# A change to a kernel

A Trainium2 kernel in raw Bass. Each change is traced through the code before it is run; then its result is given, and at the end why.

## The inputs

From the reference program:

~~~python
kernel_name = 'mk_xattn_ffn_d4_seqx_r8_6f5333'
~~~

The reference program's inputs, by name, type and shape:

~~~text
x: float32 [64, 128, 128]
ctx_1024: float32 [64, 77, 128]
mask_BxS_ff1: float32 [64, 128]
mask_BxS2_ik0: int32 [64, 77]
mask_Bx1xSxS2_fk0: float32 [64, 1, 128, 77]
L0_xattn_Ws: float32 [128, 128]
L0_xattn_W: float32 [128, 128]
L0_xattn_w: float32 [128, 1]
L0_xattn_b: float32 [1, 128]
L0_xattn_Wcw: float32 [1, 128]
L0_xattn_bcw: float32 [1]
L0_xattn_Wcb: float32 [1, 128]
L0_xattn_bcb: float32 [1]
L0_ffn_gate_w: float32 [16, 128]
L0_ffn_w1: float32 [16, 128, 64]
L0_ffn_w3: float32 [16, 128, 64]
L0_ffn_w2: float32 [16, 64, 128]
L1_xattn_Wq: float32 [128, 128]
L1_xattn_bq: float32 [128]
L1_xattn_Wkv: float32 [128, 256]
L1_xattn_bkv: float32 [256]
L1_xattn_Wo: float32 [128, 128]
L1_xattn_bo: float32 [128]
L1_ffn_gate_w: float32 [8, 128]
L1_ffn_w1: float32 [8, 128, 128]
L1_ffn_b1: float32 [8, 128]
L1_ffn_w2: float32 [8, 128, 128]
L1_ffn_b2: float32 [8, 128]
L1_ffn_w3: float32 [8, 128, 128]
L1_ffn_b3: float32 [8, 128]
L1_ffn_sw1: float32 [256, 128]
L1_ffn_sw2: float32 [256, 128]
L1_ffn_sw3: float32 [128, 256]
L2_xattn_Wq: float32 [128, 128]
L2_xattn_bq: float32 [128]
L2_xattn_Wk: float32 [128, 128]
L2_xattn_bk: float32 [128]
L2_xattn_Wv: float32 [128, 128]
L2_xattn_bv: float32 [128]
L2_xattn_Wo: float32 [128, 128]
L2_xattn_bo: float32 [128]
L2_ffn_router_prob: float32 [4, 256, 4]
L2_ffn_norm_w: float32 [128]
L2_ffn_norm_b: float32 [128]
L2_ffn_q_w: float32 [128, 128]
L2_ffn_q_b: float32 [128]
L2_ffn_k_w: float32 [128, 128]
L2_ffn_k_b: float32 [128]
L2_ffn_v_w: float32 [128, 128]
L2_ffn_v_b: float32 [128]
L2_ffn_o_w: float32 [128, 128]
L2_ffn_o_b: float32 [128]
L3_xattn_Uq: float32 [128, 128]
L3_xattn_Vq: float32 [128, 128]
L3_xattn_bq: float32 [128]
L3_xattn_Uk: float32 [128, 128]
L3_xattn_Vk: float32 [128, 128]
L3_xattn_bk: float32 [128]
L3_xattn_Uv: float32 [128, 128]
L3_xattn_Vv: float32 [128, 128]
L3_xattn_bv: float32 [128]
L3_xattn_Uo: float32 [128, 128]
L3_xattn_Vo: float32 [128, 128]
L3_xattn_bo: float32 [128]
L3_ffn_router_w: float32 [128, 64]
L3_ffn_w1: float32 [64, 128, 128]
L3_ffn_w2: float32 [64, 64, 128]
~~~

## The kernel

This version passes the check below. Parts that the changes do not touch are left out, as marked.

~~~python
from contextlib import ExitStack
import concourse.bass as bass
from concourse import mybir
F32 = mybir.dt.float32
BF16 = mybir.dt.bfloat16
I32 = mybir.dt.int32
U32 = mybir.dt.uint32
ALU = mybir.AluOpType
ACT = mybir.ActivationFunctionType
AX = mybir.AxisListType.X
B = 64
S = 128
D = 128
C = 77
# ... lines 15 to 20 left out
def real(i, n=B):
    return not isinstance(i, int) or 0 <= i < n
def past(i, back):
    return not isinstance(i, int) or i >= back
def nth_part(i, p, per, back=0):
# ... lines 26 to 28 left out
def run_slots(eng, step, lead, tail, n=B, slots=2):
    first = 4
    last = first + (n - max(lead, 2) - first) // slots * slots
    for s in range(-lead, first):
        step(s, s % slots, s // 2)
    with eng.Fori(0, (last - first) // slots) as j:
        h = eng.snap(j * (slots // 2) + first // 2)
        s0 = eng.snap(2 * h)
        for v in range(slots):
            step(s0 + v, v, h + v // 2 if v > 1 else h)
    for s in range(last, n + tail):
        step(s, s % slots, s // 2)
# ... lines 41 to 43 left out
        self.done = {n: 0 for n in names}
        ctx.callback(self.give_back, nc)
    def nth(self, name, i, back=0, n=B):
        if isinstance(i, int):
            i = min(i - back, n - 1) + back
        return i + (self.done[name] + 1 - back)
# ... lines 50 to 52 left out
def bcast(ap, axis, n):
    a = ap.unsqueeze(axis)
    shape = list(a.shape)
    shape[axis] = n
    return a.broadcast_to(shape)
def norm_vector(dve, m):
# ... lines 59 to 61 left out
    dve.tensor_tensor(t[:, 0, :], mean_even, mean_odd, ALU.add)
    dve.tensor_tensor(t[:, 1, :], mean_even, mean_odd, ALU.subtract)
    dve.tensor_tensor(t[:, 2, :], var_even, var_odd, ALU.add).then_inc(m.s_norm_a, 1)
# ... lines 65 to 68 left out
    dve.tensor_scalar(t[:, 1, :], t[:, 3, :], 0.25, EPS, ALU.mult, ALU.add).then_inc(m.s_norm_a, 1)
    dve.wait_ge(m.s_norm_a, 4 * k + 3)
    dve.scalar_tensor_tensor(out=t[:, 0, :], in0=t[:, 2, :], scalar=1.0 / D, in1=t[:, 1, :],
                             op0=ALU.mult, op1=ALU.add).then_inc(m.s_norm_a, 1)
def norm_gpsimd(pool, m):
    pool.wait_ge(m.s_norm_a, 4 * m.norms + 4)
    pool.tensor_tensor(m.RSTD[:, 0:FIRST], m.norm_tmp[:, 0, 0:FIRST], m.MINUS_HALF[:, 0:FIRST], ALU.pow) \
        .then_inc(m.s_norm_b, 1)
# ... lines 77 to 87 stand in the diff
    sfree = "copied" if topk else "sfree"
    less_max = "T" if mask is not None or topk else "sfree"
    kv_base = m.ctx_loads
    mask_base = m.mask_loads
    q = m.at
    with ExitStack() as ctx:
        def sb(name, shape, dt=F32):
            return ctx.enter_context(nc.sbuf_tensor(f"a{k}_{name}", shape, dt))
        Wq, Wk, Wv, Wo = (sb(n, [D, D]) for n in ("Wq", "Wk", "Wv", "Wo"))
# ... lines 97 to 99 left out
        bk_heads = sb("bk_heads", [D, hpg])
        bv = sb("bv", [D, D])
        bo = sb("bo", [D, D])
        y = sb("y", [S, 2, D])
        yT = sb("yT", [D, 2, S])
        cT = sb("cT", [D, 2, C])
        qT = sb("qT", [D, 2, S])
        kblk = sb("kblk", [D, 2, hpg * keys])
        vaug = sb("vaug", [keys, slots, heads * 32])
# ... lines 109 to 115 stand in the diff
        if mask is not None:
            mk = sb("mk", [S, 2, C])
        if topk:
            r1 = sb("r1", [S, 2, heads * 8])
            r2 = sb("r2", [S, 2, heads * 8])
# ... lines 121 to 123 left out
        if inner is not None:
            nw = sb("nw", [D, 1])
            nb = sb("nb", [D, 1])
            y0 = sb("y0", [S, 2, D])
            in_stats = sb("in_stats", [S, 2, 6])
            in_mv = sb("in_mv", [S, 2, 2])
# ... lines 130 to 141 stand in the diff
            nload = [0]
            @block.sync
            def _(sp):
                def load(dst, src):
                    sp.dma_start(dst, src).then_inc(m.s_weights, 16)
# ... lines 147 to 151 left out
                else:
                    load(Wq[:, :], w.Wq)
                    load(Wk[:, :], w.Wk)
                    load(Wv[:, :], w.Wv)
                    load(Wo[:, :], w.Wo)
                load(bq[:, :], w.bq.unsqueeze(1))
                load(bk[:, :], w.bk.unsqueeze(1))
                load(bv[:, :], w.bv.partition_broadcast(D))
                load(bo[:, :], w.bo.partition_broadcast(D))
                if inner is not None:
# ... lines 162 to 165 left out
            def _(pool):
                norm_gpsimd(pool, m)
            @block.vector
            def _(dve):
                dve.memset(vaug[:, :, :], 0.0).then_inc(q["prep"], 1)
# ... lines 171 to 179 stand in the diff
                    dve.wait_ge(q["fold"], 1)
                    for n, W in enumerate((Wq, Wk, Wv, Wo)):
                        last = dve.tensor_copy(W[:, :], PS[:, 0, n * D:(n + 1) * D])
                    last.then_inc(q["prep"], 1)
# ... lines 184 to 195 left out
        def _(sp):
            def step(i, v, h):
                u = v % 2
                if context is not None:
                    if past(i, 2):
                        sp.wait_ge(q["proj"], q.nth("proj", i, 2))
                    sp.dma_start(cT[:, u, :], context[:, bass.ds(i, 1), :].rearrange("p a c -> p (a c)")) \
                        .then_inc(q[f"ctx{u}"], 16)
                if mask is not None:
                    if past(i, 2):
                        sp.wait_ge(q["sfree1"], q.nth("sfree1", i, 2))
                    sp.dma_start(mk[:, u, :], mask[:, bass.ds(i, 1), :].rearrange("p a c -> p (a c)")) \
                        .then_inc(q[f"mask{u}"], 16)
            if context is not None:
# ... lines 210 to 309 stand in the diff
            def copy_pv(i, u):
# ... lines 311 to 317 stand in the diff
                    if past(i, 2):
                        act.wait_ge(q["xT"], q.nth("xT", i, 2))
                    act.activation(xw[:, u, :], yT_ps, ACT.Identity, bias=nb[:, :], scale=nw[:, :]) \
                        .then_inc(q["yT"], 1)
                else:
                    if past(i, 2):
                        act.wait_ge(q["proj"], q.nth("proj", i, 2))
                    act.activation(yT[:, u, :], yT_ps, ACT.Copy).then_inc(q["yT"], 1)
            def probabilities(i, u, g):
                act.wait_ge(q[f"PT{g}"], q.nth(f"PT{g}", i))
# ... lines 328 to 343 stand in the diff
                for j in range(hpg):
                    last = act.activation(kblk[:, u, j * keys:(j + 1) * keys], kT_ps, ACT.Identity,
                                          bias=bk_heads[:, j:j + 1], scale=m.HEAD[dh][:, j:j + 1])
                last.then_inc(q["k_by_scalar"], 1)
# ... lines 348 to 356 stand in the diff
                act.wait_ge(q["OTps"], q.nth("OTps", i))
                if past(i, 2):
                    act.wait_ge(q["out"], q.nth("out", i, 2))
                act.activation(OT[:, u, :], OT_ps, ACT.Copy).then_inc(q["OT"], 1)
            def step(s, v, h):
                a = (v + 1) % 2
# ... lines 363 to 381 stand in the diff
            norm_gpsimd_rest(pool, m)
            def add_bias(i, u):
                pool.wait_ge(q["y"], q.nth("y", i))
                xi = m.X[:, bass.ds(i, 1), :].rearrange("p a d -> p (a d)")
                if inner is None:
                    pool.tensor_tensor(xi, xi, bo[:, :], ALU.add).then_inc(q["bias"], 1)
                else:
                    pool.tensor_tensor(y0[:, u, :], y0[:, u, :], bo[:, :], ALU.add).then_inc(q["y0"], 1)
                    pool.wait_ge(q["y0"], q.nth("y0", i))
                    pool.tensor_tensor(xi, xi, y0[:, u, :], ALU.add).then_inc(q["bias"], 1)
            def distances(i, u, half):
                t3 = T[:, u, :].rearrange("p (k h c) -> p k h c", k=2, c=keys)[:, half, :, :]
                m3 = mx[:, u, :].rearrange("p (k h) -> p k h", k=2)[:, half, :]
                pool.wait_ge(q[f"mx{half}"], q.nth(f"mx{half}", i))
                pool.tensor_tensor(t3, bcast(m3, 2, keys), t3, ALU.subtract).then_inc(q[f"distance{half}"], 1)
            def step(s, v, h):
                u, a = v % 2, (v + 1) % 2
                if inner is not None and real(s + 1):
                    pool.wait_ge(q["yT"], q.nth("yT", s + 1))
                    if past(s + 1, 2):
                        pool.wait_ge(q["proj"], q.nth("proj", s + 1, 2))
                    pool.tensor_tensor(yT[:, a, :], xw[:, a, :], m.WIDTH_FEATURES[:, :], ALU.mult) \
                        .then_inc(q["xT"], 1)
                if real(s):
                    if topk:
                        for half in range(2):
                            distances(s, u, half)
# ... lines 409 to 415 left out
        def _(dve):
            def pass_wait():
                dve.sem_inc(q["passed"], 1)
            def normalise(i, u):
                xi = m.X[:, bass.ds(i, 1), :].rearrange("p a d -> p (a d)")
                mean, rstd = m.MEAN[:, bass.ds(i, 1)], m.RSTD[:, bass.ds(i, 1)]
                if not isinstance(i, int):
                    dve.wait_ge(m.s_norm_b, 2 * m.norms + 2)
                if inner is None:
                    if past(i, 2):
                        dve.wait_ge(q["yTps"], q.nth("yTps", i, 2))
                    dve.tensor_scalar(y[:, u, :], xi, mean, rstd, ALU.subtract, ALU.mult).then_inc(q["y"], 1)
                    return
                if past(i, 2):
                    dve.wait_ge(q["bias"], q.nth("bias", i, 2))
                dve.tensor_scalar(y0[:, u, :], xi, mean, rstd, ALU.subtract, ALU.mult).then_inc(q["yraw"], 1)
                dve.wait_ge(q["yraw"], q.nth("yraw", i))
                dve.bn_stats(in_stats[:, u, :], y0[:, u, :]).then_inc(q["istat"], 1)
                dve.wait_ge(q["istat"], q.nth("istat", i))
                pass_wait()
                dve.bn_aggr(in_mv[:, u, :], in_stats[:, u, :]).then_inc(q["imv"], 1)
                dve.wait_ge(q["imv"], q.nth("imv", i))
                dve.tensor_scalar(in_var[:, u, :], in_mv[:, u, 1:2], EPS, None, ALU.add).then_inc(q["ivar"], 1)
            def normalise_inner(i, u):
                dve.wait_ge(q["irstd"], q.nth("irstd", i))
                if past(i, 2):
                    dve.wait_ge(q["yTps"], q.nth("yTps", i, 2))
# ... lines 443 to 462 stand in the diff
                t4 = T[:, u, :].rearrange("p (g a c) -> p g a c", a=hpg, c=keys)[:, banks, :, :]
                t3 = T[:, u, :].rearrange("p (k h c) -> p k h c", k=2, c=keys)[:, half, :, :]
                m4 = mx[:, u, :].rearrange("p (g a) -> p g a", a=hpg)[:, banks, :]
                m3 = mx[:, u, :].rearrange("p (k h) -> p k h", k=2)[:, half, :]
                if topk:
                    dve.wait_ge(q[f"copied{half}"], q.nth(f"copied{half}", i))
                    if past(i, 2):
# ... lines 470 to 478 stand in the diff
                    for g in range(2):
                        last = dve.scalar_tensor_tensor(
                            out=t4[:, g, :, :], in0=bcast(mk[:, u, :], 1, hpg), scalar=-1.0e9,
                            in1=raw[:, g, :, :], op0=ALU.mult, op1=ALU.add)
                    last.then_inc(q[f"sfree{half}"], 1)
                    dve.wait_ge(q[f"sfree{half}"], q.nth(f"sfree{half}", i))
                    dve.tensor_reduce(m3, t3, AX, ALU.max).then_inc(q[f"mx{half}"], 1)
                    dve.wait_ge(q[f"mx{half}"], q.nth(f"mx{half}", i))
                    dve.tensor_tensor(t3, t3, bcast(m3, 2, keys), ALU.subtract).then_inc(q[f"T{half}"], 1)
                    return
                dve.tensor_reduce(m4, raw, AX, ALU.max).then_inc(q[f"mx{half}"], 1)
                dve.wait_ge(q[f"mx{half}"], q.nth(f"mx{half}", i))
                dve.tensor_tensor(t4, raw, bcast(m4, 3, keys), ALU.subtract).then_inc(q[f"sfree{half}"], 1)
            def drop_eight(i, u):
                t3 = T[:, u, :].rearrange("p (h c) -> p h c", c=keys)
                for h in range(heads):
                    if h % (heads // 2) == 0:
                        half = h // (heads // 2)
                        dve.wait_ge(q[f"distance{half}"], q.nth(f"distance{half}", i))
# ... lines 498 to 502 left out
                for h in range(heads):
                    last = dve.match_replace(t3[:, h, :], r1[:, u, 8 * h:8 * h + 8], t3[:, h, :], FAR)
                last.then_inc(q["t1"], 1)
            def drop_rest(i, u):
                t3 = T[:, u, :].rearrange("p (h c) -> p h c", c=keys)
                rest = keys - topk - 8
                dve.wait_ge(q["t1"], q.nth("t1", i))
                pass_wait()
                for h in range(heads):
                    last = dve.max(r2[:, u, 8 * h:8 * h + 8], t3[:, h, :])
                last.then_inc(q["r2"], 1)
                dve.wait_ge(q["r2"], q.nth("r2", i))
                dve.memset(r2[:, u, :].rearrange("p (h e) -> p h e", e=8)[:, :, rest:8], FAR) \
                    .then_inc(q["r2cut"], 1)
                dve.wait_ge(q["r2cut"], q.nth("r2cut", i))
                pass_wait()
                for h in range(heads):
                    last = dve.match_replace(t3[:, h, :], r2[:, u, 8 * h:8 * h + 8], t3[:, h, :], FAR)
                    if h == heads // 2 - 1:
# ... lines 522 to 587 stand in the diff
        for n in used:
            q.done[n] += B
        if context is not None:
            m.ctx_loads += 16 * (B // 2)
        if mask is not None:
# ... lines 593 to 595 left out
def layer0_cross(nc, m, t):
    n = "L0_xattn_"
    CH = 4
    NCH = -(-C // CH)
# ... lines 600 to 602 left out
    with ExitStack() as ctx:
        def sb(name, shape, dt=F32):
            return ctx.enter_context(nc.sbuf_tensor(f"l0_{name}", shape, dt))
# ... lines 606 to 609 left out
        wide = sb("wide", [D, 64])
# ... lines 611 to 613 left out
        yT = sb("yT", [D, 2, S])
# ... lines 615 to 624 left out
        rec = sb("rec", [S, 2, 1])
# ... lines 626 to 634 left out
        PS = m.PS
# ... lines 636 to 671 left out
        def _(pe):
            def turn_y(i, u):
                pe.wait_ge(q["y"], q.nth("y", i))
                if past(i, 1):
                    pe.wait_ge(q["text"], q.nth("text", i, 1))
                pe.transpose(yT_ps, y[:, u, :], m.IDENT[:, :]).then_inc(q["yTps"], 1)
            def project(i, u):
                pe.wait_ge(q["yT"], q.nth("yT", i))
                pe.matmul(feat_ps, W[:, :], yT[:, u, :], start=True, stop=True)
                pe.matmul(text_ps, Ws[:, :], seq(ctxT, i), start=True, stop=True).then_inc(q["proj"], 1)
                if past(i, 2):
                    pe.wait_ge(q["sum2"], q.nth("sum2", i, 2))
                pe.matmul(PS[:, 1 + u, 0:S], W[:, :], yT[:, u, :], start=True, stop=True).then_inc(q["projd"], 1)
            def sum_rho(i, u, part):
# ... lines 686 to 690 left out
                for c in range(lo // CH, -(-hi // CH)):
                    j, r = c % 4, c // 4
                    cols = (min(C, CH * (c + 1)) - CH * c) * S
                    last = pe.matmul(PS[32 * j:32 * j + 32, 4 + u, 0:cols], wide[:, 32 - r:64 - r],
                                     H[:, u, CH * c * S:CH * c * S + cols], start=(r == 0),
                                     stop=(part == POOL_PART and c >= hi // CH - 4), tile_position=(0, 32 * j),
                                     skip_group_check=True)
# ... lines 698 to 794 left out
        def _(dve):
# ... lines 796 to 805 left out
            def mask_rho(i, u):
# ... lines 807 to 810 left out
                turned = PS[:, 6, :].rearrange("p (k j r) -> p r j k", k=4, j=4)[:, 0:NCH // 4, :, :]
# ... lines 812 to 865 left out
G = 4
NG = B // G
N = G * S
# ... lines 869 to 909 left out
        last = dve.max(r.top[:, u, 8 * g:8 * g + 8], ex[:, g, 0:E])
# ... lines 911 to 916 left out
        last = dve.match_replace(out[:, g, :], r.top[:, u, 8 * g:8 * g + 8], ex[:, g, :], -2.0)
# ... lines 918 to 954 left out
    r.mx, r.sum, r.rec = (sb(f"r_{name}", [S, 2, G]) for name in ("mx", "sum", "rec"))
# ... lines 956 to 961 left out
def front_tensor(pe, m, q, y, yT, gate, r, E):
    PS = m.PS
    def turn_y(i, u):
        pe.wait_ge(q["y"], q.nth("y", i))
        if past(i, 1):
            pe.wait_ge(q["partsTs"], q.nth("partsTs", i, 1))
        for g in range(G):
            last = pe.transpose(PS[:, 6, g * S:(g + 1) * S], y[:, u, g * D:(g + 1) * D], m.IDENT[:, :])
        last.then_inc(q["yTps"], 1)
# ... lines 971 to 986 left out
    PS = m.PS
# ... lines 988 to 1002 left out
def layer0_experts(nc, m, t):
    n = "L0_ffn_"
    E, K, NP = 16, 4, 8
    with ExitStack() as ctx:
        def sb(name, shape, dt=F32):
            return ctx.enter_context(nc.sbuf_tensor(f"e0_{name}", shape, dt))
# ... lines 1009 to 1011 left out
        y, yT = sb("y", [S, 2, N]), sb("yT", [D, 2, N])
# ... lines 1013 to 1018 left out
        PS = m.PS
# ... lines 1020 to 1040 left out
        def _(pe):
            turn_y, logits, turn_parts = front_tensor(pe, m, q, y, yT, gate, r, E)
# ... lines 1043 to 1143 left out
def layer1_experts(nc, m, t):
    n = "L1_ffn_"
    E, K = 8, 2
    NE = E + 2
    with ExitStack() as ctx:
        def sb(name, shape, dt=F32):
            return ctx.enter_context(nc.sbuf_tensor(f"e1_{name}", shape, dt))
# ... lines 1151 to 1160 left out
        y, yT = sb("y", [S, 2, N]), sb("yT", [D, 2, N])
# ... lines 1162 to 1171 left out
        PS = m.PS
# ... lines 1173 to 1223 left out
        def _(pe):
            turn_y, logits, turn_parts = front_tensor(pe, m, q, y, yT, gate, r, E)
# ... lines 1226 to 1292 left out
        def _(act):
            copy_y, exponential, copy_parts = front_scalar(act, m, q, yT, r, E, ("value", 2))
            def step(s, u, h):
                a = (u + 1) % 2
                for e in range(NE):
                    if real(s, NG):
# ... lines 1299 to 1303 left out
                        bias = {"bias": b1[:, e:e + 1]} if e < E else {}
# ... lines 1305 to 1388 left out
def layer3_experts(nc, m, t):
    n = "L3_ffn_"
    E, K, CAP, I = 64, 4, 128, 64
    SLOTS = E * CAP
    NP = E // 2
    with ExitStack() as ctx:
        def sb(name, shape, dt=F32):
            return ctx.enter_context(nc.sbuf_tensor(f"e3_{name}", shape, dt))
# ... lines 1397 to 1407 left out
        PS = m.PS
        with ExitStack() as inner:
            def sc(name, shape, dt=F32):
                return inner.enter_context(nc.sbuf_tensor(f"e3r_{name}", shape, dt))
# ... lines 1412 to 1416 left out
            y, yT = sc("y", [S, 2, N]), sc("yT", [D, 2, N])
# ... lines 1418 to 1421 left out
            lsum, rec = sc("lsum", [S, 2, G]), sc("rec", [S, 2, G])
# ... lines 1423 to 1451 left out
            with nc.Block() as block:
# ... lines 1453 to 1461 left out
                def _(pe):
# ... lines 1463 to 1477 left out
                    def positions(i, u):
# ... lines 1479 to 1483 left out
                        for g in range(G):
                            out = PS[:, 5, g * E:(g + 1) * E]
                            pe.matmul(out, before[:, :], mask[:, u, g * E:(g + 1) * E], start=(g == 0), stop=False,
                                      skip_group_check=True)
                            for c in range(g):
                                pe.matmul(out, ones[:, :], mask[:, u, c * E:(c + 1) * E], start=False, stop=False,
                                          skip_group_check=True)
                            last = pe.matmul(out, ones[:, :], ahead[:, u, :], start=False, stop=(g == G - 1),
                                             skip_group_check=True)
# ... lines 1493 to 1536 left out
                def _(dve):
                    def normalise(i, u, h):
                        if not isinstance(i, int) or i >= 2:
                            dve.wait_ge(q[f"scat{u}"], h * (G * K * 16))
                        if not isinstance(i, int) or i * G >= FIRST:
                            dve.wait_ge(m.s_norm_b, 2 * m.norms + 2)
                        y3 = y[:, u, :].rearrange("p (g d) -> p g d", d=D)
                        dve.tensor_tensor(y3, group(m.X, i), bcast(m.MEAN[:, bass.ds(i * G, G)], 2, D),
                                          ALU.subtract).then_inc(q["centred"], 1)
                        dve.wait_ge(q["centred"], q.nth("centred", i))
                        dve.tensor_tensor(y3, y3, bcast(m.RSTD[:, bass.ds(i * G, G)], 2, D), ALU.mult) \
                            .then_inc(q["y"], 1)
# ... lines 1549 to 1641 left out
        with ExitStack() as inner:
            def sc(name, shape, dt=F32):
                return inner.enter_context(nc.sbuf_tensor(f"e3x_{name}", shape, dt))
            xin = sc("xin", [CAP, 2, 2 * D])
            xT = sc("xT", [D, 2, 2 * CAP])
# ... lines 1647 to 1655 left out
            def slots(table, i):
# ... lines 1657 to 1758 left out
        with ExitStack() as inner:
            yk = inner.enter_context(nc.sbuf_tensor("e3c_yk", [S, 2, K * D], F32))
            part = inner.enter_context(nc.sbuf_tensor("e3c_part", [S, 2, K * D], F32))
# ... lines 1762 to 1798 left out
            def _(sp):
                def step(s, u, h):
                    sp.wait_ge(q["sum"], q.nth("sum", s))
                    sp.dma_start(t["out"][bass.ds(s, 1), :, :].rearrange("b s d -> (b s) d"),
                                 part[:, u, (K - 1) * D:K * D]).then_inc(q[f"out{u}"], 16)
                run_slots(sp, step, 0, 0)
                for u in range(2):
                    sp.wait_ge(q[f"out{u}"], B // 2 * 16)
def program(nc, t):
    with ExitStack() as ctx:
        def sb(name, shape, dt=F32):
            return ctx.enter_context(nc.sbuf_tensor(name, shape, dt))
        def sem(name):
            return ctx.enter_context(nc.semaphore(name))
# ... lines 1813 to 1821 left out
        m.WIDTH_TOKENS = sb("WIDTH_TOKENS", [S, D])
# ... lines 1823 to 1825 left out
        m.PS = ctx.enter_context(nc.psum_tensor("PS", [128, 8, BANK], F32))
        m.s_weights = sem("weights")
        m.s_norm_a = sem("norm_parts")
        m.s_norm_b = sem("norm_rstd")
# ... lines 1830 to 1840 stand in the diff
            layer(nc, m, t)
            m.norms += 1
def load_x(nc, m, t):
    with ExitStack() as ctx:
# ... lines 1845 to 1848 left out
        consts = [(m.IDENT, "c_ident"), (m.WIDTH_TOKENS, "c_width_tokens"), (m.WIDTH_FEATURES, "c_width_features"),
# ... lines 1850 to 1874 left out
    w.Wq, w.Wk, w.Wv, w.Wo = t[n + "Wq"], t[n + "Wkv"][:, 0:D], t[n + "Wkv"][:, D:2 * D], t[n + "Wo"]
    w.bq, w.bk, w.bv, w.bo = t[n + "bq"], t[n + "bkv"][0:D], t[n + "bkv"][D:2 * D], t[n + "bo"]
    attention_layer(nc, m, 0, w, heads=16, keys=C, scale=8 ** -0.5, context=t["ctxT"])
# ... lines 1878 to 1880 left out
    w.Wq, w.Wk, w.Wv, w.Wo = (t[n + f"W{c}T"] for c in "qkvo")
    w.bq, w.bk, w.bv, w.bo = (t[n + f"b{c}"] for c in "qkvo")
    attention_layer(nc, m, 1, w, heads=16, keys=C, scale=8 ** -0.5, context=t["ctxT"], mask=t["mask"])
# ... lines 1884 to 1886 left out
    w.Wq, w.Wk, w.Wv, w.Wo = (t[n + f"{c}_wT"] for c in "qkvo")
    w.bq, w.bk, w.bv, w.bo = (t[n + f"{c}_b"] for c in "qkvo")
    w.nw, w.nb = t[n + "norm_w"], t[n + "norm_b"]
    attention_layer(nc, m, 2, w, heads=8, keys=S, scale=D ** -0.5, inner=True)
# ... lines 1891 to 1894 left out
    w.bq, w.bk, w.bv, w.bo = (t[n + f"b{c}"] for c in "qkvo")
    attention_layer(nc, m, 3, w, heads=16, keys=C, scale=8 ** -0.5, context=t["ctxT_reversed"], topk=64,
                    lowrank=True)
def laid_out(inputs):
# ... lines 1899 to 1930 left out
    half = 2 * pair[None, :, None] + (f // 64)[None, None, :]
# ... lines 1932 to 1934 left out
    part = 24 + 8 * np.arange(3)
    out["c_pick_bias"] = (mine[:, None, :] & (row[:, None, None] // 8 * 8 == part[None, :, None])).astype(np.float32)
    for dh in (8, 16):
# ... lines 1938 to 1954 left out
~~~

## The check

Each version is built for the chip and then run in the instruction-level simulator with its race detector on. The run must end, and the outputs must be finite and agree with the reference within bounds. A version can fail by a data race, a semaphore race, a deadlock, NaN or inf, wrong values, a read of memory that it has not written, or a refusal by the build. The simulator fills memory that was never written with NaN and refuses most reads of bytes that still belong to an earlier tile.

## Change 1, to the kernel above

~~~diff
--- before.py
+++ after.py
@@ -77,11 +77,18 @@
 def norm_gpsimd_rest(pool, m):
     pool.tensor_tensor(m.RSTD[:, FIRST:B], m.norm_tmp[:, 0, FIRST:B], m.MINUS_HALF[:, FIRST:B], ALU.pow) \
         .then_inc(m.s_norm_b, 1)
+def head_columns(ap, hps):
+    if hps == 1:
+        return ap.rearrange("p (t a z) -> p t a z", a=1, z=32)
+    return ap.rearrange("p (t a z) -> p t a z", a=4, z=16)[:, :, 0:4:3, :]
 def attention_layer(nc, m, k, w, heads, keys, scale, context=None, mask=None, topk=0, lowrank=False,
                     inner=None):
     dh = D // heads
     hpg = 32 // dh
-    groups = heads // 4
+    hps = 16 // dh
+    pitch = 32 // hps
+    wide = heads * pitch
+    turns = heads // 4
     lag = 2 if topk else 1
     slots = 4
     k_ready = "k_by_scalar" if topk else "k"
@@ -109,7 +116,7 @@
         mx = sb("mx", [S, 2, heads])
         T = sb("T", [S, 2, heads * keys])
         Pr = sb("Pr", [keys, 2, heads * S])
-        oT = sb("oT", [D, 2, groups * S])
+        oT = sb("oT", [D, 2, wide])
         rec = sb("rec", [S, 2, heads])
         O = sb("O", [S, 2, D])
         OT = sb("OT", [D, 2, S])
@@ -130,12 +137,13 @@
             in_var = sb("in_var", [S, 2, 1])
             in_rstd = sb("in_rstd", [S, 2, 1])
             xw = sb("xw", [D, 2, S])
-            tmp = sb("tmp", [S, 2, D])
+            Wcut = sb("Wcut", [D, 4, D])
         PS = m.PS
         yT_ps = PS[:, 5, 0:128]
-        qT_ps = PS[:, 5, 128:256]
-        OT_ps = PS[:, 5, 256:384]
-        kT_ps = PS[:, 7, 0:keys] if k_ready == "k" else PS[:, 5, 384:384 + keys]
+        qT_ps = PS[:, 4, 0:128]
+        pv_ps = PS[:, 6, 0:wide]
+        OT_ps = PS[:, 6, 0:128]
+        kT_ps = PS[:, 4, 128:128 + keys] if topk else PS[:, 7, 0:keys]
         v_ps = PS[0:keys, 7, 128:256]
         out_ps = PS[:, 7, 256:384]
         with nc.Block() as block:
@@ -171,9 +179,13 @@
                 norm_vector(dve, m)
                 dve.wait_ge(m.s_weights, loaded)
                 dve.wait_ge(q["prep"], m.preps + 1)
-                dve.memset(vaug[:, :, :].rearrange("p u (h e) -> p (u h) e", e=32)[:, :, dh:dh + 1], 1.0)
+                dve.memset(head_columns(vaug[:, :, :].rearrange("p u c -> p (u c)"), hps)[:, :, :, dh:dh + 1], 1.0)
                 if inner is not None:
                     dve.tensor_tensor(bo[:, :], bo[:, :], m.WIDTH_TOKENS[:, :], ALU.mult)
+                    dve.memset(Wcut[:, :, :], 0.0).then_inc(q["cut"], 1)
+                    dve.wait_ge(q["cut"], 1)
+                    for e in range(4):
+                        dve.tensor_copy(Wcut[0:D >> e, e, 0:D >> e], Wo[0:D >> e, 0:D >> e])
                 dve.tensor_scalar(bk_heads[:, :], m.HEAD[dh][:, :], bk[:, :], None, ALU.mult)
                 dve.tensor_scalar(bqs[:, :], bq[:, :], scale, None, ALU.mult).then_inc(q["prep"], 1)
                 if lowrank:
@@ -210,100 +222,128 @@
                 run_slots(sp, step, 0, 0, slots=slots)
         @block.tensor
         def _(pe):
-            def scores(i, u, g):
-                if g == 0:
-                    pe.wait_ge(q["q"], q.nth("q", i))
-                    pe.wait_ge(q[k_ready], q.nth(k_ready, i))
-                if g % 2 == 0 and past(i, 1):
-                    pe.wait_ge(q[f"{sfree}{g // 2}"], q.nth(f"{sfree}{g // 2}", i, 1))
-                last = pe.matmul(PS[:, g, 0:hpg * keys], qT[32 * g:32 * g + 32, u, :],
-                                 kblk[32 * g:32 * g + 32, u, :], start=True, stop=True,
-                                 tile_position=(32 * g, 0))
-                if g % 2 == 1:
-                    last.then_inc(q[f"scores{g // 2}"], 1)
+            def scores(i, u):
+                pe.wait_ge(q["q"], q.nth("q", i))
+                pe.wait_ge(q[k_ready], q.nth(k_ready, i))
+                if past(i, 1):
+                    pe.wait_ge(q[f"{sfree}0"], q.nth(f"{sfree}0", i, 1))
+                    pe.wait_ge(q[f"{sfree}1"], q.nth(f"{sfree}1", i, 1))
+                for g in range(4):
+                    last = pe.matmul(PS[:, g, 0:hpg * keys], qT[32 * g:32 * g + 32, u, :],
+                                     kblk[32 * g:32 * g + 32, u, :], start=True, stop=True,
+                                     tile_position=(32 * g, 0))
+                last.then_inc(q["scores"], 1)
             def turn_y(i, u):
                 pe.wait_ge(q["y"], q.nth("y", i))
-                if past(i, lag + 3):
-                    pe.wait_ge(q["OT"], q.nth("OT", i, lag + 3))
+                last_turn = f"P{turns - 1}"
+                if past(i, lag + 2):
+                    pe.wait_ge(q[last_turn], q.nth(last_turn, i, lag + 2))
                 pe.transpose(yT_ps, y[:, u, :], m.IDENT[:, :]).then_inc(q["yTps"], 1)
-            def project(i, u, h):
-                pe.wait_ge(q["yT"], q.nth("yT", i))
-                if inner is not None:
-                    pe.wait_ge(q["xT"], q.nth("xT", i))
-                kv = yT
+            def project_context(i, u, h):
                 if context is not None:
                     pe.wait_ge(q[f"ctx{u}"], h * 16 + (16 + kv_base))
                     kv = cT
-                pe.matmul(qT_ps, Wq[:, :], yT[:, u, :], start=True, stop=True)
+                else:
+                    pe.wait_ge(q["xT"], q.nth("xT", i))
+                    kv = yT
                 if past(i, lag + 3):
                     pe.wait_ge(q["x"], q.nth("x", i, lag + 3))
-                pe.matmul(kT_ps, Wk[:, :], kv[:, u, :], start=True, stop=True)
-                pe.matmul(v_ps, kv[:, u, :], Wv[:, :], start=True, stop=True).then_inc(q["proj"], 1)
+                if not topk:
+                    pe.matmul(kT_ps, Wk[:, :], kv[:, u, :], start=True, stop=True)
+                pe.matmul(v_ps, kv[:, u, :], Wv[:, :], start=True, stop=True).then_inc(q["projv"], 1)
+            def project_query(i, u):
+                if inner is not None:
+                    pe.wait_ge(q["xT"], q.nth("xT", i))
+                else:
+                    pe.wait_ge(q["yT"], q.nth("yT", i))
+                freed = f"P{turns - 2}"
+                if past(i, lag + 1):
+                    pe.wait_ge(q[freed], q.nth(freed, i, lag + 1))
+                if topk:
+                    pe.matmul(kT_ps, Wk[:, :], cT[:, u, :], start=True, stop=True)
+                pe.matmul(qT_ps, Wq[:, :], yT[:, u, :], start=True, stop=True).then_inc(q["proj"], 1)
             def turn_scores(i, u, g):
-                half = g // (groups // 2)
-                if g in (0, groups // 2):
+                half = g // (turns // 2)
+                if g in (0, turns // 2):
                     pe.wait_ge(q[f"{less_max}{half}"], q.nth(f"{less_max}{half}", i))
-                if g == 0:
-                    if past(i, 1):
-                        pe.wait_ge(q[f"P{groups - 1}"], q.nth(f"P{groups - 1}", i, 1))
+                if g >= 2:
+                    pe.wait_ge(q[f"P{g - 2}"], q.nth(f"P{g - 2}", i))
+                elif g == 0:
+                    pe.wait_ge(q["q"], q.nth("q", i, -lag))
+                    if topk:
+                        pe.wait_ge(q[k_ready], q.nth(k_ready, i, -lag))
                 else:
-                    pe.wait_ge(q[f"P{g - 1}"], q.nth(f"P{g - 1}", i))
+                    pe.wait_ge(q["yT"], q.nth("yT", i, -(lag + 1)))
                 for j in range(4):
                     c = (4 * g + j) * keys
-                    last = pe.transpose(PS[0:keys, 4, j * S:(j + 1) * S], T[:, u, c:c + keys],
+                    last = pe.transpose(PS[0:keys, 4 + g % 2, j * S:(j + 1) * S], T[:, u, c:c + keys],
                                         m.IDENT[:, :])
                 last.then_inc(q[f"PT{g}"], 1)
             def weigh_values(i, u, v):
                 pe.wait_ge(q["v"], q.nth("v", i))
                 if past(i, 1):
-                    pe.wait_ge(q["O"], q.nth("O", i, 1))
-                for g in range(groups):
-                    pe.wait_ge(q[f"P{g}"], q.nth(f"P{g}", i))
-                    for j in range(4):
-                        c = 4 * g + j
-                        last = pe.matmul(PS[32 * j:32 * j + 32, 6, g * S:(g + 1) * S],
-                                         vaug[:, v, c * 32:c * 32 + 32],
-                                         Pr[:, u, c * S:(c + 1) * S], start=True, stop=True,
-                                         tile_position=(0, 32 * j))
+                    pe.wait_ge(q["OT"], q.nth("OT", i, 1))
+                for g in range(2):
+                    for t in range(turns // 2):
+                        done = f"P{g * (turns // 2) + t}"
+                        pe.wait_ge(q[done], q.nth(done, i))
+                    for p in range(hps):
+                        for j in range(4):
+                            c = (4 * g + j) * hps + p
+                            last = pe.matmul(PS[32 * j:32 * j + 32, 6, g * S:(g + 1) * S],
+                                             vaug[:, v, c * 32:c * 32 + 32],
+                                             Pr[:, u, c * S:(c + 1) * S], start=(p == 0), stop=(p == hps - 1),
+                                             tile_position=(0, 32 * j), skip_group_check=True)
                 last.then_inc(q["pv"], 1)
             def turn_back(i, u):
                 pe.wait_ge(q["oT"], q.nth("oT", i))
-                for g in range(groups):
+                for g in range(2):
                     last = pe.transpose(PS[:, 6, g * S:(g + 1) * S], oT[:, u, g * S:(g + 1) * S],
                                         m.IDENT[:, :])
                 last.then_inc(q["back"], 1)
             def turn_out(i, u):
                 pe.wait_ge(q["O"], q.nth("O", i))
-                if k_ready != "k":
-                    pe.wait_ge(q[k_ready], q.nth(k_ready, i, -(lag + 2)))
-                pe.wait_ge(q["q"], q.nth("q", i, -(lag + 2)))
                 pe.transpose(OT_ps, O[:, u, :], m.IDENT[:, :]).then_inc(q["OTps"], 1)
             def project_out(i, u):
                 pe.wait_ge(q["OT"], q.nth("OT", i))
-                pe.wait_ge(q[k_ready], q.nth(k_ready, i, -(lag + 2)))
+                if not topk:
+                    pe.wait_ge(q[k_ready], q.nth(k_ready, i, -(lag + 2)))
                 pe.wait_ge(q["v"], q.nth("v", i, -(lag + 2)))
-                pe.matmul(out_ps, OT[:, u, :], Wo[:, :], start=True, stop=True).then_inc(q["out"], 1)
+                if inner is None:
+                    last = pe.matmul(out_ps, OT[:, u, :], Wo[:, :], start=True, stop=True)
+                else:
+                    for e in range(4):
+                        last = pe.matmul(PS[32 * e:32 * e + 32, 7, 256:384], OT[:, u, 32 * e:32 * e + 32],
+                                         Wcut[:, e, :], start=True, stop=True, tile_position=(0, 32 * e))
+                last.then_inc(q["out"], 1)
             def step(s, v, h):
                 u, a = v % 2, (v + 1) % 2
-                use, end = s - lag, s - lag - 1
-                for g in range(4):
-                    if real(s):
-                        scores(s, u, g)
-                    if real(end) and g == 2:
-                        turn_out(end, (v - lag - 1) % 2)
-                    if real(end) and g == 3:
-                        project_out(end, (v - lag - 1) % 2)
-                    if real(use) and g < groups:
-                        turn_scores(use, (v - lag) % 2, g)
-                    if real(s + 1) and g == 0:
-                        turn_y(s + 1, a)
-                    if real(end) and g == 0:
-                        turn_back(end, (v - lag - 1) % 2)
-                    if real(s + 1) and g == 1:
-                        project(s + 1, a, h + (v + 1) // 2 - v // 2)
+                use, end, fin = s - lag, s - lag - 1, s - lag - 2
+                if real(fin):
+                    project_out(fin, (v - lag - 2) % 2)
+                if real(s):
+                    scores(s, u)
+                if real(s + 1):
+                    turn_y(s + 1, a)
+                if real(use):
+                    turn_scores(use, (v - lag) % 2, 0)
+                    turn_scores(use, (v - lag) % 2, 1)
+                if real(s + 1) and context is not None:
+                    project_context(s + 1, a, h + (v + 1) // 2 - v // 2)
+                if real(end):
+                    turn_back(end, (v - lag - 1) % 2)
+                if real(use) and turns == 4:
+                    turn_scores(use, (v - lag) % 2, 2)
+                    turn_scores(use, (v - lag) % 2, 3)
+                if real(end):
+                    turn_out(end, (v - lag - 1) % 2)
+                if real(s + 1):
+                    if context is None:
+                        project_context(s + 1, a, 0)
+                    project_query(s + 1, a)
                 if real(use):
                     weigh_values(use, (v - lag) % 2, (v - lag) % slots)
-            run_slots(pe, step, 1, lag + 1, slots=slots)
+            run_slots(pe, step, 1, lag + 2, slots=slots)
         @block.scalar
         def _(act):
             act.activation(m.scratch[:, 0:1], m.scratch[:, 1:2], ACT.Exp)
@@ -311,7 +351,7 @@
                 act.wait_ge(q["pv"], q.nth("pv", i))
                 if past(i, 2):
                     act.wait_ge(q["back"], q.nth("back", i, 2))
-                act.activation(oT[:, u, :], PS[:, 6, 0:groups * S], ACT.Copy).then_inc(q["oT"], 1)
+                act.activation(oT[:, u, :], pv_ps, ACT.Copy).then_inc(q["oT"], 1)
             def copy_yT(i, u):
                 act.wait_ge(q["yTps"], q.nth("yTps", i))
                 if inner is not None:
@@ -328,16 +368,17 @@
                 if past(i, 2):
                     act.wait_ge(q["pv"], q.nth("pv", i, 2))
                 part = Pr[:, u, g * BANK:(g + 1) * BANK]
+                turned = PS[0:keys, 4 + g % 2, :]
                 if topk:
-                    act.activation(part, PS[0:keys, 4, :], ACT.Abs).then_inc(q[f"abs{g}"], 1)
+                    act.activation(part, turned, ACT.Abs).then_inc(q[f"abs{g}"], 1)
                     act.wait_ge(q[f"abs{g}"], q.nth(f"abs{g}", i))
                     act.activation(part, part, ACT.Exp, scale=-1.0).then_inc(q[f"P{g}"], 1)
                 else:
-                    act.activation(part, PS[0:keys, 4, :], ACT.Exp).then_inc(q[f"P{g}"], 1)
+                    act.activation(part, turned, ACT.Exp).then_inc(q[f"P{g}"], 1)
             def copy_q(i, u):
                 act.wait_ge(q["proj"], q.nth("proj", i))
                 if past(i, 2):
-                    act.wait_ge(q["scores1"], q.nth("scores1", i, 2))
+                    act.wait_ge(q["scores"], q.nth("scores", i, 2))
                 act.activation(qT[:, u, :], qT_ps, ACT.Identity, bias=bqs[:, :], scale=scale) \
                     .then_inc(q["q"], 1)
             def spread_k(i, u):
@@ -348,9 +389,9 @@
             def copy_scores(i, u, half):
                 banks = slice(2 * half, 2 * half + 2)
                 t4 = T[:, u, :].rearrange("p (g c) -> p g c", g=4)[:, banks, :]
-                act.wait_ge(q[f"scores{half}"], q.nth(f"scores{half}", i))
+                act.wait_ge(q["scores"], q.nth("scores", i))
                 if past(i, 2):
-                    turned = f"PT{groups // 2 * (half + 1) - 1}"
+                    turned = f"PT{turns // 2 * (half + 1) - 1}"
                     act.wait_ge(q[turned], q.nth(turned, i, 2))
                 act.activation(t4, PS[:, banks, 0:hpg * keys], ACT.Copy).then_inc(q[f"copied{half}"], 1)
             def copy_OT(i, u):
@@ -363,19 +404,26 @@
                 use, end = s - lag, s - lag - 1
                 if real(end):
                     copy_pv(end, (v - lag - 1) % 2)
-                for g in range(4):
-                    if real(use) and g < groups:
-                        probabilities(use, (v - lag) % 2, g)
-                    if real(s + 1) and g == 0:
-                        copy_yT(s + 1, a)
-                    if real(s + 1) and g == 1:
-                        copy_q(s + 1, a)
-                        if k_ready == "k_by_scalar":
-                            spread_k(s + 1, a)
-                    if real(end) and g == 1:
-                        copy_OT(end, (v - lag - 1) % 2)
-                    if topk and real(s) and g % 2 == 1:
-                        copy_scores(s, v % 2, g // 2)
+                if real(s + 1):
+                    copy_yT(s + 1, a)
+                if real(use):
+                    probabilities(use, (v - lag) % 2, 0)
+                if topk and real(s):
+                    copy_scores(s, v % 2, 0)
+                if real(use):
+                    probabilities(use, (v - lag) % 2, 1)
+                    if turns == 4:
+                        probabilities(use, (v - lag) % 2, 2)
+                if topk and real(s):
+                    copy_scores(s, v % 2, 1)
+                if real(end):
+                    copy_OT(end, (v - lag - 1) % 2)
+                if real(use) and turns == 4:
+                    probabilities(use, (v - lag) % 2, 3)
+                if real(s + 1):
+                    copy_q(s + 1, a)
+                    if k_ready == "k_by_scalar":
+                        spread_k(s + 1, a)
             run_slots(act, step, 1, lag + 1, slots=slots)
         @block.gpsimd
         def _(pool):
@@ -443,20 +491,15 @@
                 dve.tensor_scalar(y[:, u, :], y0[:, u, :], in_mv[:, u, 0:1], in_rstd[:, u, :],
                                   ALU.subtract, ALU.mult).then_inc(q["y"], 1)
             def norm_heads(i, u):
-                pv = PS[:, 6, 0:groups * S].rearrange("p (h e) -> p h e", e=32)
+                pv = pv_ps.rearrange("p (h e) -> p h e", e=pitch)
                 dve.wait_ge(q["back"], q.nth("back", i))
                 dve.reciprocal(rec[:, u, :], pv[:, :, dh:dh + 1].rearrange("p h e -> p (h e)")) \
                     .then_inc(q["rec"], 1)
                 dve.wait_ge(q["rec"], q.nth("rec", i))
                 if past(i, 2):
                     dve.wait_ge(q["OTps"], q.nth("OTps", i, 2))
-                last = dve.tensor_tensor(O[:, u, :].rearrange("p (h e) -> p h e", e=dh), pv[:, :, 0:dh],
-                                         bcast(rec[:, u, :], 2, dh), ALU.mult)
-                if inner is not None:
-                    last.then_inc(q["Oall"], 1)
-                    dve.wait_ge(q["Oall"], q.nth("Oall", i))
-                    last = dve.tensor_tensor(O[:, u, :], O[:, u, :], m.WIDTH_TOKENS[:, :], ALU.mult)
-                last.then_inc(q["O"], 1)
+                dve.tensor_tensor(O[:, u, :].rearrange("p (h e) -> p h e", e=dh), pv[:, :, 0:dh],
+                                  bcast(rec[:, u, :], 2, dh), ALU.mult).then_inc(q["O"], 1)
             def subtract_max(i, u, h, half):
                 banks = slice(2 * half, 2 * half + 2)
                 raw = PS[:, banks, 0:hpg * keys].rearrange("p g (a c) -> p g a c", c=keys)
@@ -470,9 +513,9 @@
                         dve.wait_ge(q[f"distance{half}"], q.nth(f"distance{half}", i, 2))
                     dve.tensor_reduce(m3, t3, AX, ALU.max).then_inc(q[f"mx{half}"], 1)
                     return
-                dve.wait_ge(q[f"scores{half}"], q.nth(f"scores{half}", i))
+                dve.wait_ge(q["scores"], q.nth("scores", i))
                 if past(i, 2):
-                    turned = f"PT{groups // 2 * (half + 1) - 1}"
+                    turned = f"PT{turns // 2 * (half + 1) - 1}"
                     dve.wait_ge(q[turned], q.nth(turned, i, 2))
                 if mask is not None:
                     dve.wait_ge(q[f"mask{u}"], h * 16 + (16 + mask_base))
@@ -522,66 +565,59 @@
                         last.then_inc(q["T0"], 1)
                 last.then_inc(q["T1"], 1)
             def spread_k(i, u):
-                dve.wait_ge(q["proj"], q.nth("proj", i))
+                dve.wait_ge(q["projv"], q.nth("projv", i))
                 if past(i, 2):
-                    dve.wait_ge(q["scores1"], q.nth("scores1", i, 2))
+                    dve.wait_ge(q["scores"], q.nth("scores", i, 2))
                 dve.scalar_tensor_tensor(
                     out=kblk[:, u, :].rearrange("p (a c) -> p a c", c=keys),
                     in0=bcast(kT_ps, 1, hpg), scalar=bk[:, :],
                     in1=bcast(m.HEAD[dh][:, :], 2, keys), op0=ALU.add, op1=ALU.mult).then_inc(q["k"], 1)
             def place_v(i, v):
+                dve.wait_ge(q["projv"], q.nth("projv", i))
                 if past(i, slots):
                     dve.wait_ge(q["pv"], q.nth("pv", i, slots))
-                if k_ready != "k":
-                    dve.wait_ge(q["proj"], q.nth("proj", i))
-                dve.tensor_tensor(vaug[:, v, :].rearrange("p (h e) -> p h e", e=32)[:, :, 0:dh],
-                                  v_ps.rearrange("p (h e) -> p h e", e=dh),
-                                  bv[0:keys, :].rearrange("p (h e) -> p h e", e=dh), ALU.add) \
+                dve.tensor_tensor(head_columns(vaug[:, v, :], hps)[:, :, :, 0:dh],
+                                  v_ps.rearrange("p (t a e) -> p t a e", a=hps, e=dh),
+                                  bv[0:keys, :].rearrange("p (t a e) -> p t a e", a=hps, e=dh), ALU.add) \
                     .then_inc(q["v"], 1)
             def residual(i, u):
                 xi = m.X[:, bass.ds(i, 1), :].rearrange("p a d -> p (a d)")
                 dve.wait_ge(q["out"], q.nth("out", i))
                 dve.wait_ge(q["bias"], q.nth("bias", i))
-                if inner is None:
-                    dve.tensor_tensor(xi, out_ps, xi, ALU.add).then_inc(q["x"], 1)
-                else:
-                    dve.tensor_tensor(tmp[:, u, :], out_ps, m.WIDTH_TOKENS[:, :], ALU.mult) \
-                        .then_inc(q["tmp"], 1)
-                    dve.wait_ge(q["tmp"], q.nth("tmp", i))
-                    dve.tensor_tensor(xi, tmp[:, u, :], xi, ALU.add).then_inc(q["x"], 1)
+                dve.tensor_tensor(xi, out_ps, xi, ALU.add).then_inc(q["x"], 1)
                 dve.wait_ge(q["x"], q.nth("x", i))
                 dve.bn_stats(m.STATS[:, bass.ds(i, 1), :].rearrange("p a d -> p (a d)"), xi)
             def step(s, v, h):
                 u, a = v % 2, (v + 1) % 2
-                end = s - lag - 1
+                end, fin = s - lag - 1, s - lag - 2
                 if topk and real(s - 1):
                     drop_eight(s - 1, a)
+                if real(fin):
+                    residual(fin, (v - lag - 2) % 2)
+                if not topk and real(s):
+                    subtract_max(s, u, h, 0)
                 if real(end):
                     norm_heads(end, (v - lag - 1) % 2)
-                if not topk and real(s):
-                    subtract_max(s, u, h, 0)
+                if real(s):
+                    if topk:
+                        subtract_max(s, u, h, 0)
+                    subtract_max(s, u, h, 1)
+                if topk and real(s - 1):
+                    drop_rest(s - 1, a)
+                if inner is not None and real(s + 2):
+                    normalise(s + 2, u)
+                if inner is None and real(s + 2):
+                    normalise(s + 2, u)
                 if real(s + 1):
+                    place_v(s + 1, (v + 1) % slots)
                     if k_ready == "k":
                         spread_k(s + 1, a)
-                    place_v(s + 1, (v + 1) % slots)
-                if inner is not None and real(s + 2):
-                    normalise(s + 2, u)
-                if topk and real(s - 1):
-                    drop_rest(s - 1, a)
-                if topk and real(s):
-                    subtract_max(s, u, h, 0)
-                if real(s):
-                    subtract_max(s, u, h, 1)
-                if real(end):
-                    residual(end, (v - lag - 1) % 2)
-                if inner is None and real(s + 2):
-                    normalise(s + 2, u)
                 if inner is not None and real(s + 2):
                     normalise_inner(s + 2, u)
-            run_slots(dve, step, 2, lag + 1, slots=slots)
-        used = ["y", "yTps", "yT", "proj", "q", k_ready, "v", "scores0", "scores1", f"{sfree}0", f"{sfree}1", "mx0", "mx1", "pv", "oT", "back",
-                "rec", "O", "OTps", "OT", "out", "bias", "x"]
-        used += [f"{n}{g}" for n in ("PT", "P") for g in range(groups)]
+            run_slots(dve, step, 2, lag + 2, slots=slots)
+        used = ["y", "yTps", "yT", "proj", "projv", "q", k_ready, "v", "scores", f"{sfree}0", f"{sfree}1", "mx0", "mx1",
+                "pv", "oT", "back", "rec", "O", "OTps", "OT", "out", "bias", "x"]
+        used += [f"{n}{g}" for n in ("PT", "P") for g in range(turns)]
         used += ["distance0", "distance1"] if topk else []
         used += ["T0", "T1"] if less_max == "T" else []
         used += ["xT"] if inner is not None else []
@@ -1830,11 +1866,11 @@
         m.norms = m.weight_loads = m.ctx_loads = m.mask_loads = m.preps = 0
         m.at = Signals(ctx, nc, "at", [
             "prep", "fold", "ctx0", "ctx1", "mask0", "mask1",
-            "y", "yTps", "yT", "proj", "q", "k", "k_by_scalar", "v", "scores0", "scores1", "sfree0", "sfree1",
+            "y", "yTps", "yT", "proj", "projv", "q", "k", "k_by_scalar", "v", "scores", "sfree0", "sfree1",
             "copied0", "copied1", "distance0", "distance1", "mx0", "mx1", "pv", "oT", "back",
             "rec", "O", "OTps", "OT", "out", "bias", "x", "T0", "T1", "xT", "PT0", "PT1", "PT2", "PT3",
             "P0", "P1", "P2", "P3", "passed", "r1", "t1", "r2", "r2cut", "abs0", "abs1", "abs2", "abs3",
-            "y0", "yraw", "istat", "imv", "ivar", "irstd", "Oall", "tmp"])
+            "y0", "yraw", "istat", "imv", "ivar", "irstd", "cut"])
         load_x(nc, m, t)
         for layer in (layer0_cross, layer0_experts, layer1_cross, layer1_experts, layer2_cross,
                       layer2_self, layer3_cross, layer3_experts):
~~~

### Trace

1. The diff, in order.
   - `head_columns` is added, with `hps`, `pitch`, `wide` and `turns`.
   - `oT` becomes `[D, 2, wide]`. `Wcut [D,4,D]` replaces `tmp`.
   - PSUM: `qT_ps` moves to bank 4. `OT_ps` moves to bank 6. `kT_ps` goes to bank 4 under `topk`, else bank 7. `v_ps` and `out_ps` stay in bank 7.
   - Setup: the ones columns of `vaug`, the semaphore `cut`, and the `Wcut` copies.
   - TensorE: one `scores` semaphore, `project` split into `project_context` (`projv`) and `project_query` (`proj`), alternating banks 4 and 5 for turned scores, paired heads in `weigh_values`, split `project_out`, and a new step order with tail `lag + 2`.
   - ScalarE: reads of `turned`, new order.
   - VectorE: `norm_heads`, `place_v`, `residual`, and a new order in which `normalise` now precedes `place_v`.
   - Semaphore lists are changed to match.

2. Does the packing put every head in its place? With 16 heads, dh=8, hps=2, pitch=16, wide=256. `[:, :, 0:4:3, :]` of 64-column groups picks columns 0:16 and 48:64. Head c=2t is read from 64t to 64t+32 with its values in rows 0:16. Head 2t+1 is read from 64t+32 with values in rows 16:32, and the other half was zeroed. Row 32j+16p for c=(4g+j)*2+p becomes, after `turn_back`, column 16c, which matches `e=pitch`. With 8 heads, dh=16, hps=1, pitch=32, wide=256, the same arithmetic holds. The ones column lies at dh in both.

3. Does the accumulation survive? For each g, p=0 starts quadrants j=0..3 and p=1 adds to them. The start for g=1 clears bank 6's bits on a quadrant only after g=0 has finished there. The Trainium skill's PSUM page says `first_mm` clears bits over bank × quadrants and not data, so g=0's sums stay.

4. Does `Pr` exist when read? Group g waits for `P{g*(turns//2)+t}`: P0,P1 then P2,P3 for 16 heads, P0 then P1 for 8. The heads covered agree.

5. Bank 4, lag 1, step s: `scores(s)` waits for `q` of s, so ScalarE has read `qT_ps(s)` before `turn_scores(s-1, 0)`. For g=2, P0 is awaited. `project_query(s+1)` waits for `P{turns-2}` at s+1-2 = s-1, the last read of bank 4. At s=0, `project_query(1)` has no P wait, but `scores(0)` already waited for `q(0)`. Under `topk` it also waited for `k_by_scalar(0)`. Closed.

6. Bank 5: `turn_y(s+1)` waits for the last odd P at s+1-(lag+2) = s-lag-1, the previous step's use. `turn_scores` g=1 waits for `yT` at use+lag+1 = s+1. In the prologue, `project_query(0)` waits for `yT(0)` (or `xT(0)`) before `turn_y(1)`. Closed.

7. Bank 6: `weigh_values(use)` waits for `OT(use-1)`. `copy_pv` precedes `turn_back` through `oT`, and `norm_heads` precedes `turn_out` through `O`. Each change of owner has its wait.

8. `Wcut`: the memset increments `cut`, VectorE waits for 1, then four copies fill `0:D>>e` (128, 64, 32, 16). `prep` is incremented later on the same engine. Each quadrant matmul has M=32 and tile `(0, 32e)`, matching its output start. The lines that give `WIDTH_TOKENS` its values are left out, so the widths 128 to 16 per token group cannot be checked. Space grows by 2048-1024 bytes, less the 1024 or more saved elsewhere: no concern.

9. Bank 7, late steps. `project_context(s+1)` overwrites `v_ps`, whose previous content v(s) is read by `place_v(s)`. Which wait covers that read? `project_out(fin)` waits for `v` at fin+lag+2 = s. It runs at the head of the step, but only where `real(fin)`, so for s ≥ lag+2. Middle trip, lag 2, s=10: fin=6, `v` must reach the count of item 10. Covered. `x(fin)` covers `out_ps`.

10. Bank 7, first steps, layers without `topk`. At s=0 nothing waits for `v(0)` directly, but `scores(0)` waits for `k(0)`. In VectorE's step s=-1, `place_v(0)` is now issued before `spread_k(0)`, and the skill's notes call VectorE strict FIFO. `k(0)` therefore follows the read of `v_ps(0)`. The new order closes these layers.

11. Bank 7, first steps, layer 3 (`topk=64`, lag 2, fin=s-4). Here `k_ready` is `k_by_scalar`, incremented by ScalarE, which waits for `proj` and says nothing of `place_v`. TensorE from `projv(0)` to `project_context(1)`:
    - s=-1: `project_query(0)` waits for `yT(0)`.
    - s=0: fin=-4, no `project_out`. `scores(0)` waits for `q(0)` and `k_by_scalar(0)`. `turn_y(1)` waits for `y(1)`. use=-2, no turns. `project_context(1)` waits for `ctx1`; `past(1, 5)` is false, so no `x` wait.

12. Does `y(1)` carry it? VectorE at s=-1 runs `if inner is None and real(s + 2): normalise(s + 2, u)`, giving `y(1)`, and only then `place_v(s + 1, ...)` for item 0. The removed order had `place_v(s+1)` first and `normalise(s+2)` last, so `y(1)` then implied that `v_ps(0)` had been read. Now the increment of `y(1)` comes before that read. `place_v(0)` waits only for `projv(0)`.

13. Does another chain help? ctx DMAs of items 0 and 1 have no `proj` wait. ScalarE's `copy_q(0)` and `spread_k(0)` depend on `proj(0)` and nothing from `place_v`. The first `v` wait on TensorE is `weigh_values(0)` at s=2. So the matmul of v(1) into `PS[0:77, 7, 128:256]` and VectorE's read of v(0) there are unordered.

14. Later prologue trips: s=1, `y(2)` comes before `place_v(1)` in VectorE's step 0. s=2, `T0(0)` comes from `drop_rest(0)` in VectorE's step 1, ahead of `place_v(2)`. s=3 is alike. The first cover is at s=4, `project_out(0)` waiting for v(4).

15. Deadlock check. `turn_scores` g=1 needs `yT(s+1)`, and ScalarE copies it before the probabilities. `T1(use)` comes from VectorE's previous step. The negative-back waits clip at item 63. `projv` and `scores` are in `used` and in the signal list. No cycle shows, and no operand looks refusable.

16. Weighing: values, waits and layout elsewhere close. The one fault is layer 3's prologue, where the order of `normalise` and `place_v` was swapped while `project_context` has no direct wait for `v`. The missing edge exists on every schedule, and a race detector can see it even if VectorE happens to be quick. Same bank and quadrants, TensorE write against VectorE read: the forecast is a data race.

Verdict before the run: it fails with a data race (chance of passing: 9 in 100).

### Result

The version failed with a data race.

~~~text
PsumBankConflict: PSUM bank conflict (core 0): PE WRITE(PS) and the earlier DVE READ(PS) both use PSUM bank 7, partitions 0-31, and nothing orders them: the earlier instruction is DVE instruction #5176 and engine PE is only synchronized with DVE instructions through #5175.
Prior Instruction I-14131 : DVE TensorTensor wait:S[at_projv]>=193 out=[dt.float32@a3_vaug_set:[[2048, 77], [64, 8], [48, 2], [1, 8]]] in=[dt.float32@PS_set+3712:[[4096, 77], [1, 128]], dt.float32@a3_bv_set:[[128, 77], [1, 128]]] op=AluOpType.add  update:S[at_v]++1
Current Instruction I-12570 :  PE Matmult wait:S[at_ctx1]>=1040 out=[dt.float32@PS_set+3712:[[4096, 77], [1, 128]]] in=[dt.float32@a3_Wv_set:[[128, 128], [1, 128]], dt.float32@a3_cT_set+77:[[154, 128], [1, 77]]] start_tensor_calc=True stop_tensor_calc=True tile_size=(128, 128) tile_position=(0, 0)  update:S[at_projv]++1
~~~

## Trying a fix

Steps 11 to 13 found it: DVE #5176, waiting for `at_projv` ≥ 193, is layer 3's `place_v(0)`; the PE matmul waiting for `at_ctx1` ≥ 1040 is `project_context(1)`. The v matmul needs the previous item's `v`, so the wait belongs beside that write.

~~~diff
--- before.py
+++ after.py
@@ -249,4 +249,6 @@
                 if past(i, lag + 3):
                     pe.wait_ge(q["x"], q.nth("x", i, lag + 3))
+                if topk and past(i, 1):
+                    pe.wait_ge(q["v"], q.nth("v", i, 1))
                 if not topk:
                     pe.matmul(kT_ps, Wk[:, :], kv[:, u, :], start=True, stop=True)
~~~

Before each layer 3 v matmul, TensorE now waits until `place_v` has read the previous item's `v_ps`. That read belongs to VectorE's step s-1 and needs only work TensorE issues by its own step s-1, so no cycle arises; `project_out` already waits for the same count later on. Other layers are unchanged. The remaining risk is a second fault in the rest of layer 3, which the run never reached; its banks 4, 5 and 6 appear covered. Chance of passing: 90 in 100.

The patched version passed the check.

The pass bears out the missing edge and shows no second fault; the patched version was not run on a chip. The patch cures the fault: in the first trips TensorE's next v matmul now comes after that read. From s=4 its wait repeats `project_out`'s. "Before each layer 3 v matmul" is false: `past(i, 1)` skips item 0. Moving layer 3's `normalise` after `place_v` would restore the old cover (not run).

## Why change 1 failed

The deciding rule comes from the message and the Trainium skill's PSUM page: two engines on one bank and quadrant must be ordered. Before the change, `project` reached its matmuls through `yT`, and so through a `y` that VectorE incremented after `place_v` of the item before.

That page reports error 1004 and wrong reads for a TensorE write against a VectorE read, and v(0) could also be overwritten. A chip would be exposed to harm (not run).

The trace in hindsight. Steps 11 to 13 decided it: they found the reported pair, and step 12 named the reordering that removed the cover.

Step 8 is false in "less the 1024 or more saved elsewhere". `Wcut` and `tmp` exist only in the inner layer, which has 8 heads. There `oT` was `groups * S` = 256 wide and is still 256, so nothing is saved and the net growth is 1024 bytes per partition. The 2048 bytes saved in `oT` belong to the 16-head layers.

Step 8 also left the `WIDTH_TOKENS` widths open because their lines are left out. The patched version's pass settles that doubt for the simulator, and agrees with what steps 2, 3 and 15 say of packing, accumulation and deadlock. The later uncovered trips of step 14 recount correctly, and the same `v` wait covers them.

To carry over. When an engine's steps are reordered or a producer's semaphore is split, list each read or write of shared memory, PSUM or SBUF, that was covered only by a later increment on the same engine. Then retrace the first trips of every layer variant, where the `past(...)` and `real(...)` guards drop the other waits.
